# A change to a kernel

A Trainium2 kernel in raw Bass. Each change is traced through the code before it is run; then its result is given, and at the end why.

## The inputs

From the reference program:

~~~python
kernel_name = 'mk_gnn_preln_d2_gnn_r8_8c6726'
~~~

The reference program's inputs, by name, type and shape:

~~~text
x: float32 [6250, 128]
src: int32 [106250]
dst: int32 [106250]
L0_gnn_W: float32 [128, 128]
L0_gnn_b: float32 [128]
L1_gnn_Wq: float32 [128, 128]
L1_gnn_bq: float32 [128]
L1_gnn_Wk: float32 [128, 128]
L1_gnn_bk: float32 [128]
L1_gnn_Wv: float32 [128, 128]
L1_gnn_bv: float32 [128]
L1_gnn_gamma: float32 [128]
L1_gnn_beta: float32 [128]
~~~

## The kernel

This version passes the check below. Parts that the changes do not touch are left out, as marked.

~~~python
import concourse.bass as bass
from concourse import mybir
from contextlib import ExitStack
F32, F16, BF16 = mybir.dt.float32, mybir.dt.float16, mybir.dt.bfloat16
I32, U16 = mybir.dt.int32, mybir.dt.uint16
ALU = mybir.AluOpType
ACT = mybir.ActivationFunctionType
AX = mybir.AxisListType
ds = bass.ds
P = 128
D = 128
HEADS, HD = 8, 16
NODES, EDGES = 6250, 106250
NB = -(-NODES // P)
QUAD = 4
NODE_QUADS = -(-NB // QUAD)
LAST_QUAD = NB - (NODE_QUADS - 1) * QUAD
HALF_QUADS = NODE_QUADS // 2
NT = NODE_QUADS * QUAD
SPAN = 8
GROUPS = 4
# ... lines 22 to 25 left out
LAST_TILE, LAST_FILL = EDGES // P, EDGES % P
# ... lines 27 to 32 left out
RANK_BODIES, RANKS = 5, 2 * -(-NB // 10)
RANK_START = 5
SORT_BODIES = BODIES - RANK_BODIES
SORTS = -(-ET // (SORT_BODIES * GROUPS))
V2S = SORTS - 1
SORT_T = SORTS * GROUPS * SORT_BODIES
PART_BODIES = [SORT_BODIES - SORT_BODIES // 2, SORT_BODIES // 2]
LAST_SORTS = [max(1, min(SORTS, LAST_TILE + 1 - (SORT_T - (GROUPS - k) * SORTS))) for k in range(GROUPS)]
CUT = PART_BODIES[0] * GROUPS * SORTS
PARTS, TILES = [slice(0, CUT), slice(CUT, SORT_T)], [CUT, SORT_T - CUT]
WIDTH = [-(-n // 8) * 8 for n in (NB + CUT, NB + (LAST_TILE + 1 - CUT) + NB)]
QUADS = 4
GROUP = QUAD * QUADS
FETCHED = GROUP - QUAD
PASSES = -(-sum(WIDTH) // FETCHED)
ST = -(-(PASSES + 1) * FETCHED // P) * P
FT = -(-(PASSES + 1) * QUAD // P) * P
WINDOWS = 3
# ... lines 51 to 54 left out
LIN = 16
MID = 255
EPS_H, EPS_OUT, EPS_SUM = 1e-5, 1e-6, 1e-8
def build(nc, x_in, src_in, dst_in, src_by_lane_in, dst_by_lane_in, dst_rows_in, w0_in, b0_in, wqkv_in, bqkv_in, gamma_in, beta_in,
          y_tab, kv_tab, tile_tab, src_tab, low_tab, out):
    ctx = ExitStack()
    def sb(name, shape, dt=F32):
        return ctx.enter_context(nc.sbuf_tensor(name, shape, dt))
    def sem(name):
        return ctx.enter_context(nc.semaphore(name))
# ... lines 65 to 73 left out
    with ctx:
# ... lines 75 to 82 left out
        nbias = sb("nbias", [P, NT])
        iota = sb("iota", [P, 512])
        lane = sb("lane", [P, 1])
        ident = sb("ident", [P, P])
# ... lines 87 to 100 left out
        var_ready, std_done, norm_ready = sem("var_ready"), sem("std_done"), sem("norm_ready")
        pool_step, pool_steps = sem("pool_step"), [0]
# ... lines 103 to 106 left out
        dve, dve_steps = sem("dve"), [0]
        def then(ins):
            dve_steps[0] += 1
            ins.then_inc(dve, 1)
            nc.vector.wait_ge(dve, dve_steps[0])
        def moments(engine, after, eps, part=slice(0, NT)):
            to = lambda t: t[:, part]
            of = lambda n: stats[:, part, n]
# ... lines 115 to 121 left out
        with ExitStack() as c1, nc.Block() as block:
# ... lines 123 to 135 left out
            pos, run, tmp_f, away = (cols[:, n, :] for n in (HI, LO, V2, V1))
            staged = sb1("staged", [P, 4, GROUPS * SORTS])
            minus = sb1("minus", [P, 4, GROUPS * SORTS])
            sbk = sb1("sbk", [P, SORT_T], F16)
# ... lines 140 to 152 left out
            count = sb1("count", [P, 2, NB])
            first = sb1("first", [P, 2, RANK_BODIES * RANKS])
            tiles_i = sb1("tiles_i", [P, 2, NB], I32)
            tiles = sb1("tiles", [P, 2, NB])
# ... lines 157 to 176 left out
            tile_f, first_f = (flat_hi[:, n * 2 * SORT_T:(n + 1) * 2 * SORT_T].bitcast(F32) for n in range(2))
# ... lines 178 to 190 left out
            in_x, in_rest, in_dst, in_lane, in_w = sem("in_x"), sem("in_rest"), sem("in_dst"), sem("in_lane"), sem("in_w")
            iota_ready, const_ready = sem("iota_ready"), sem("const_ready")
            ends_ready, rows_done = sem("ends_ready"), sem("rows_done")
            stats_done = sem("stats_done")
            tiles_deg_done = sem("tiles_deg_done")
            lanes_ready, deg_done = sem("lanes_ready"), sem("deg_done")
            hot_lanes, hot_used = sem("hot_lanes"), sem("hot_used")
            h_done = sem("h_done")
            deg_ready, sdeg_done, y_ready, y_stored, acc_set = (
                sem("deg_ready"), sem("sdeg_done"), sem("y_ready"), sem("y_stored"), sem("acc_set"))
            buckets_ready, below_ready, count_ready, count_done = (
                sem("buckets_ready"), sem("below_ready"), sem("count_ready"), sem("count_done"))
            per_group = lambda name: [sem(f"{name}{k}") for k in range(GROUPS)]
# ... lines 204 to 206 left out
            t_ready = sem("t_ready")
            rel_set, more_rel_set, cols_staged = sem("rel_set"), sem("more_rel_set"), sem("cols_staged")
            more_ready, more_done, more_acc = sem("more_ready"), sem("more_done"), sem("more_acc")
            rank_step, part_done = sem("rank_step"), sem("part_done")
            bucket_hot, off_ready = sem("bucket_hot"), sem("off_ready")
            y_part = lambda n: slice(Y_ENDS[n - 1] if n > 0 else 0, Y_ENDS[n])
            @block.sync
            def _(sp):
                sp.dma_start(dst_c[:, 0:ET], dst_in).then_inc(in_dst, 16)
                sp.dma_start(src_l, src_by_lane_in).then_inc(in_lane, 16)
                sp.dma_start(x[:, :, :], x_in).then_inc(in_x, 16)
                sp.dma_start(src_c[:, 0:ET], src_in).then_inc(in_rest, 16)
                sp.dma_start(dst_l, dst_by_lane_in).then_inc(in_rest, 16)
                sp.dma_start(dst_rows, dst_rows_in).then_inc(in_rest, 16)
                sp.dma_start(w0[:, :], w0_in).then_inc(in_w, 16)
                sp.dma_start(wqkv[:, :], wqkv_in).then_inc(in_w, 16)
                sp.dma_start(b0[:, :], b0_in).then_inc(in_w, 16)
                sp.dma_start(bqkv[:, :], bqkv_in).then_inc(in_w, 16)
                sp.dma_start(gamma[:, :], gamma_in).then_inc(in_w, 16)
                sp.dma_start(beta[:, :], beta_in).then_inc(in_w, 16)
                sp.wait_ge(in_w, 16 * 6)
                sp.wait_ge(const_ready, 1)
# ... lines 229 to 231 left out
                sp.dma_start(by_group[:, :, 0:2 * P], zeros.unsqueeze(1).to_broadcast([P, groups, 2 * P])).then_inc(y_stored, 16)
                sp.dma_start(by_group[:, :, 2 * P:ROW], zeros[:, 0:META].unsqueeze(1).to_broadcast([P, groups, META])).then_inc(y_stored, 16)
                for n in range(Y_PARTS):
                    sp.wait_ge(y_ready, n + 1)
                    part = slice(y_part(n).start, min(y_part(n).stop, NB))
                    sp.dma_start(y_tab.rearrange("(j p) d -> p j d", p=P)[:, part, :], h[:, part, :]).then_inc(y_stored, 16)
                sp.wait_ge(y_stored, 16 * (2 + Y_PARTS))
# ... lines 239 to 260 left out
            def _(v):
                for k in range(GROUPS):
                    v.sem_inc(hot_ready[k], 1)
                    v.sem_inc(hi_ready[k], 1)
                v.sem_inc(acc_done[GROUPS - 2], 1)
                v.sem_inc(rank_step, RANK_START)
                v.sem_inc(hot_lanes, SLOTS)
                v.sem_inc(more_ready, NB)
                v.sem_inc(more_rel_set, NB)
                v.sem_inc(more_acc, NB + 1)
# ... lines 271 to 283 left out
                nc.vector.tensor_scalar(ident[:, :], iota[:, 0:P], lane[:, :], None, ALU.is_equal).then_inc(const_ready, 1)
# ... lines 285 to 299 left out
                nc.vector.tensor_copy(sbk[:, :], tmp_i[:, :]).then_inc(buckets_ready, 1)
# ... lines 301 to 321 left out
                nc.vector.scalar_tensor_tensor(out=nbias[:, :], in0=mean[:, :], scalar=-1.0, in1=rstd[:, :],
                                               op0=ALU.mult, op1=ALU.mult).then_inc(norm_ready, 1)
# ... lines 324 to 331 left out
                nc.vector.tensor_tensor(count[:, :, :], fewer[:, :, 1:NB + 1], fewer[:, :, 0:NB], ALU.subtract).then_inc(count_ready, 1)
                v.wait_ge(sdeg_done, 1)
                then(nc.vector.reciprocal(dinv[:, :], deg[:, :]))
                v.wait_ge(h_done, NODE_QUADS)
                for n in range(Y_PARTS):
                    part = y_part(n)
                    nc.vector.tensor_tensor(h[:, part, :], h[:, part, :],
                                            dinv[:, part].unsqueeze(2).to_broadcast([P, part.stop - part.start, D]), ALU.mult).then_inc(y_ready, 1)
# ... lines 340 to 348 left out
                then(nc.vector.tensor_tensor(row_f[:, 1, :], row_f[:, 1, :], row_f[:, 0, :], ALU.subtract))
                then(nc.vector.tensor_tensor_scan(row_f[:, 2, :], row_f[:, 1, :], zeros_h[0:1, 0:EG], float(NB - 1), ALU.add, ALU.add))
                then(nc.vector.tensor_tensor(row_f[:, 2, :], row_f[:, 2, :], row_f[:, 1, :], ALU.subtract))
                then(nc.vector.tensor_tensor(row_f[:, 2, :], row_f[:, 2, :], row_f[:, 0, :], ALU.subtract))
                then(nc.vector.tensor_copy(more_tab[:, 0:BODIES, 1:GROUPS + 1], by_body[:, 2, :, :]))
                then(nc.vector.tensor_copy(more_tab[:, 1:BODIES + 1, 0], by_body[:, 2, :, GROUPS - 1]))
                then(nc.vector.scalar_tensor_tensor(out=dst_c[:, past], in0=bad[:, :], scalar=16.0, in1=dst_c[:, past],
                                                    op0=ALU.mult, op1=ALU.add))
# ... lines 357 to 360 left out
                flat = lambda t: t[:, :, :].rearrange("p a b -> p (a b)")
                low = fewer[:, 0, 0:NB]
                then(nc.vector.tensor_copy(tiles_i[:, :, :], total))
                then(nc.vector.tensor_scalar(tiles_i[:, 1, :], tiles_i[:, 0, :], P - 1, None, ALU.bitwise_and))
                then(nc.vector.tensor_copy(low, tiles_i[:, 1, :]))
                then(nc.vector.scalar_tensor_tensor(out=tiles_i[:, 1, :], in0=total[:, 1, :], scalar=-1.0, in1=low,
                                                    op0=ALU.add, op1=ALU.add))
# ... lines 368 to 380 stand in the diff
                then(nc.vector.memset(pos, 0.0))
                v.wait_ge(in_rest, 16 * 3)
                then(nc.vector.tensor_scalar(tmp_i[:, :], src_l, P - 1, None, ALU.bitwise_and))
                then(nc.vector.tensor_scalar(cols[:, V1, :], tmp_i[:, :], 1.0, None, ALU.add))
                then(nc.vector.tensor_scalar(tmp_i[:, :], dst_l, 11, None, ALU.arith_shift_right))
                then(nc.vector.scalar_tensor_tensor(out=cols[:, V1, :], in0=tmp_i[:, :], scalar=256.0, in1=cols[:, V1, :],
                                                    op0=ALU.mult, op1=ALU.add))
# ... lines 388 to 392 left out
                def more_hots(i, k, b, more):
                    nc.vector.tensor_scalar(more_rel[:, :], dst_c[:, ds(i * BODY + k * SPAN, SPAN)], base[:, ds(b, 1)], None,
                                            ALU.subtract).then_inc(more_rel_set, 1)
# ... lines 396 to 408 left out
                def relative(i, k, b):
                    nc.vector.tensor_scalar(rel[:, k, :], dst_c[:, ds(i * BODY + k * SPAN, SPAN)], base[:, ds(b, 1)], None,
                                            ALU.subtract).then_inc(rel_set, 1)
# ... lines 412 to 444 left out
                with v.Fori(0, RANK_BODIES) as i:
                    def rank(k, half):
                        begin, end = k * RANKS // GROUPS, (k + 1) * RANKS // GROUPS
                        for n in (range(begin, begin + 1), range(begin + 1, end))[half]:
# ... lines 449 to 451 left out
                            for part in range(2):
                                v.wait_ge(rank_step, done + part - 1)
                                nc.vector.tensor_tensor_scan(ps_run[part][:, 0:TILES[part]], ohb[n % 2][:, PARTS[part]],
                                                             ps_iota[:, P:P + 1].to_broadcast([P, TILES[part]]), first[:, part, ds(b, 1)],
                                                             ALU.add, ALU.add).then_inc(rank_step, 1)
                            for part in range(2):
                                v.wait_ge(rank_step, done + part + 1)
                                v.nop(nofuse=True)
                                nc.vector.copy_predicated(pos[:, PARTS[part]], ohb[n % 2][:, PARTS[part]].bitcast(U16),
                                                          ps_run[part][:, 0:TILES[part]]).then_inc(rank_step, 1)
                    edges(i, rank)
                v.wait_ge(rank_step, RANK_START + 4 * RANK_BODIES * RANKS)
                v.wait_ge(bucket_hot, RANK_BODIES * RANKS + 3)
# ... lines 465 to 478 stand in the diff
                then(nc.vector.tensor_scalar(tile_f, sbk[:, :], float(NB), NOWHERE, ALU.is_ge, ALU.mult))
                then(nc.vector.tensor_tensor(pos, pos, tile_f, ALU.add))
                def take_sorted(part, own, to):
                    v.wait_ge(part_done, part + 1)
                    w = WIDTH[part]
                    then(nc.vector.tensor_copy(tmp_i[:, 0:w], ps_sort[part][0][:, 0:w]))
                    src_i = src_s[:, :].bitcast(I32)
                    if part > 0:
                        nc.vector.tensor_scalar(count[:, 0, :].bitcast(I32), tmp_i[:, 0:NB], 255, None, ALU.bitwise_and)
                    then(nc.vector.tensor_scalar(src_i[:, to], tmp_i[:, own], 255, None, ALU.bitwise_and))
                    then(nc.vector.tensor_scalar(tmp_i[:, 0:w], tmp_i[:, 0:w], 8, None, ALU.arith_shift_right))
                    nc.vector.tensor_copy(src_s[:, to], src_i[:, to])
                    then(nc.vector.scalar_tensor_tensor(out=dst_s[:, to], in0=tmp_i[:, own], scalar=2048.0,
                                                        in1=ps_sort[part][1][:, own], op0=ALU.mult, op1=ALU.add))
                begin = 0
                for part in range(2):
                    def sort_body(n, sorts):
                        def move(k, half):
                            if k == 0 and half == 0:
# ... lines 498 to 501 left out
                                nc.vector.tensor_scalar(minus[:, :, :], part_of, -1.0, None, ALU.mult).then_inc(cols_staged, 1)
# ... lines 503 to 568 left out
            def _(act):
# ... lines 570 to 578 left out
                act.sem_inc(below_ready, 2)
# ... lines 580 to 585 left out
                act.wait_ge(norm_ready, 1)
# ... lines 587 to 595 left out
                for n in range(Y_PARTS):
                    part = y_part(n)
                    act.wait_ge(y_ready, n + 1)
                    nc.scalar.activation(acc[:, part, 0:D], h[:, part, :], ACT.Copy).then_inc(acc_set, 1)
                def set_idx(i, k):
                    nc.scalar.activation(idx[:, k, :], src_c[:, ds(i * BODY + k * SPAN, SPAN)], ACT.Copy).then_inc(idx_set[k], 1)
# ... lines 602 to 607 left out
                def of_bucket(b, slot):
                    act.wait_ge(bucket_hot, b + 1)
                    nc.scalar.activation(off, sbk[:, :], ACT.Abs, bias=iota[:, ds(b, 1)], scale=-1.0).then_inc(off_ready, 1)
                    act.wait_ge(off_ready, b + 1)
                    act.wait_ge(rank_step, b * 4 + (RANK_START - 4))
                    nc.scalar.activation(ohb[slot][:, :], off, ACT.Relu, bias=1.0, scale=-1.0).then_inc(bucket_hot, 1)
                act.sem_inc(bucket_hot, 1)
# ... lines 615 to 621 left out
                for k in range(GROUPS):
                    act.sem_inc(v1_ready[k], 1)
                def values(n, sorts):
                    act.wait_ge(cols_staged, n * 2 + 2)
                    for k in range(GROUPS):
                        act.wait_ge(v1_ready[(k - 2) % GROUPS], n + (1 if k < 2 else 2))
                        for m in range(sorts[k]):
                            last = nc.scalar.activation(sort_t[:, k % 2, m, :], iota_h[:, 0:P], ACT.Abs,
                                                        bias=minus[:, LO, k * SORTS + m:k * SORTS + m + 1])
# ... lines 631 to 633 left out
                        for m in range(sorts[k]):
                            c = k * SORTS + m
                            for to, v in ((sort_v1, V1),) if m < V2S else ((sort_v1, V1), (sort_v2, V2)):
                                last = nc.scalar.activation(to[:, k % 2, m, :], sort_t[:, k % 2, m, :], ACT.Relu,
                                                            bias=staged[:, v, c:c + 1], scale=minus[:, v, c:c + 1])
# ... lines 639 to 644 left out
            def _(pe):
                pe.sem_inc(hot_used, SLOTS)
                for k in range(GROUPS):
                    if k < GROUPS - 1:
                        pe.sem_inc(sum_done[k], 1)
                    pe.sem_inc(moved[k], 1)
                pe.sem_inc(more_done, NB)
# ... lines 652 to 702 left out
                begin = 0
                for part in range(2):
# ... lines 705 to 717 left out
                    with pe.Fori(begin, begin + PART_BODIES[part] - part) as n:
# ... lines 719 to 721 left out
                    begin += PART_BODIES[part]
# ... lines 723 to 727 left out
        src_t = sb("src_t", [P, ST + FT])
        dst_t = sb("dst_t", [P, ST])
        pass_tab = sb("pass_tab", [1, PASSES + 2, GROUP + QUAD], I32)
        with ExitStack() as c3, nc.Block() as block:
            def sb3(name, shape, dt=F32):
                return c3.enter_context(nc.sbuf_tensor(name, shape, dt))
            def ps3(name, shape):
# ... lines 735 to 746 stand in the diff
            fetched_tab, filled_tab, window_tab = tabs[:, 0:ST], tabs[:, ST:ST + FT], tabs[:, ST + FT:ST + 2 * FT]
            rows_of_tiles = by_tile[:, :].rearrange("p (g c) -> p g c", c=ROW)
            filled_dst = hT[:, :, :, :].rearrange("p s k d -> p (s k) d")
            LOW, HIGH, TIDX, NARROW, RANK, BEFORE, MOVE, FILL = range(8)
            slots = sb3("slots", [P, 8, TG])
# ... lines 752 to 754 left out
            fetched = sb3("fetched", [P, 2])
            twelves = sb3("twelves", [1, PASSES])
            ps_t = [ps3(f"ps_t{k}", [P, QUAD, P]) for k in range(2)]
            ps_w = [ps3(f"ps_w{k}", [P, QUAD, D]) for k in range(2)]
            ps_qkv = [ps3(f"ps_qkv{k}", [P, 512]) for k in range(QUAD)]
# ... lines 760 to 767 stand in the diff
                sem("scattered"), sem("slots_in"), sem("slots_turned"), sem("tables_in"))
            halves_made, halves_stored = sem("halves_made"), sem("halves_stored")
# ... lines 770 to 776 stand in the diff
            def pairs(engine, end, pair, stops):
                begin = 0
                for stop in sorted(stops) + [end]:
                    if stop > begin:
                        with engine.Fori(begin, stop) as i:
                            pair(i)
                    stops.get(stop, nothing)()
                    begin = stop
            def quads(engine, step, stops={}):
                def pair(i):
                    for s in range(2):
                        step(i * 2 + s, s, i, QUAD)
                full = NODE_QUADS - 1
                pairs(engine, full // 2, pair, stops)
                for n in range(full - full % 2, full):
                    step(n, n % 2, n // 2, QUAD)
                step(full, full % 2, full // 2, LAST_QUAD)
            def quads_ahead(engine, first, second, stops={}, before_last=nothing):
                def both(n, s, tiles):
                    first(n + 1, 1 - s, tiles)
                    second(n, s, QUAD)
                def pair(i):
                    for s in range(2):
                        both(i * 2 + s, s, QUAD)
                first(0, 0, QUAD)
                full = NODE_QUADS - 2
                pairs(engine, full // 2, pair, stops)
                for n in range(full - full % 2, full):
                    both(n, n % 2, QUAD)
                before_last()
                both(full, full % 2, LAST_QUAD)
                second(full + 1, (full + 1) % 2, LAST_QUAD)
            @block.scalar
            def _(act):
                act.sem_inc(aT_ready, 2)
                act.sem_inc(hT_ready, 2)
                def scale(n, s, tiles):
                    act.wait_ge(a_turned, n + 1)
                    for k in range(tiles):
                        last = nc.scalar.activation(a[:, s, k, :], acc[:, ds(n * QUAD + k, 1), 0:D], ACT.Copy,
                                                    scale=dinv[:, ds(n * QUAD + k, 1)])
                    last.then_inc(a_ready, 1)
                def keep_aT(n, s, tiles):
                    act.wait_ge(a_turned, n + 3)
                    act.wait_ge(w_done, n + 1)
                    nc.scalar.activation(aT[:, s, 0:tiles, :], ps_t[s][:, 0:tiles, :], ACT.Copy).then_inc(aT_ready, 1)
                def deviation(n, part):
                    act.wait_ge(var_ready, norms_before + n + 1)
                    nc.scalar.activation(rstd[:, part], rstd[:, part], ACT.Sqrt).then_inc(std_done, 1)
# ... lines 826 to 840 stand in the diff
                    by_pass = lambda tab, per_pass: tab[:, 0:(PASSES + 1) * per_pass].rearrange("p (i k) -> p i k", k=per_pass)
                    here, ahead = slice(0, PASSES + 1), slice(1, PASSES + 2)
                    act.wait_ge(tables_in, 16 * 3)
                    for to, of in ((pass_tab[:, ahead, 0:QUAD], by_pass(fetched_tab, FETCHED)[:, :, 2 * QUAD:FETCHED]),
                                   (pass_tab[:, ahead, QUAD:2 * QUAD], by_pass(filled_tab, QUAD)),
# ... lines 846 to 848 left out
                        nc.scalar.activation(to, of, ACT.Copy)
                def halve_slots():
                    act.wait_ge(slots_in, 16)
                    nc.scalar.activation(src_h, by_slot[:, :, 0:P], ACT.Copy).then_inc(halves_made, 1)
                    nc.scalar.activation(low_h, by_slot[:, ST // P:(ST + FT) // P, P:2 * P], ACT.Copy).then_inc(halves_made, 1)
# ... lines 854 to 872 stand in the diff
                        last = nc.tensor.transpose(ps_qkv[n][:, k * P:(k + 1) * P], by_tile[:, (n * 4 + k) * P:(n * 4 + k + 1) * P], ident[:, :])
                last.then_inc(tiles_turned, 1)
                def turn(n, s, tiles, rows, ready, kept, turned):
                    pe.wait_ge(ready, n + 1)
                    pe.wait_ge(kept, n + 1)
                    for k in range(tiles):
                        last = nc.tensor.transpose(ps_t[s][:, k, :], rows(n, s, k), ident[:, :])
                    last.then_inc(turned, 1)
                def layer(n, s, tiles):
                    pe.wait_ge(aT_ready, n + 3)
                    pe.wait_ge(x1_done, n + 1)
                    nc.tensor.matmul(ps_w[s][:, 0:tiles, :], ones_b[0:BIAS_ROWS, :], b0_parts[0:BIAS_ROWS, 0:tiles, :], start=True, stop=False)
                    for k in range(tiles):
                        last = nc.tensor.matmul(ps_w[s][:, k, :], aT[:, s, k, :], w0[:, :], start=False, stop=k == tiles - 1)
                    last.then_inc(w_done, 1)
                quads_ahead(pe, lambda n, s, tiles: turn(n, s, tiles, lambda n, s, k: a[:, s, k, :], a_ready, aT_ready, a_turned), layer)
                pe.wait_ge(narrow_ready, 1)
                flat_w = ps_w[0][:, :, :].rearrange("p k d -> p (k d)")
                nc.tensor.matmul(flat_w[:, 0:TG], lower[:, :], slots[:, NARROW, :], start=True, stop=True)
                nc.tensor.matmul(flat_w[:, TG:2 * TG], ones[:, :], slots[:, NARROW, :], start=True, stop=True).then_inc(prefix_done, 1)
                def qkv(n, s, tiles):
                    pe.wait_ge(hT_ready, n + 3)
                    for k in range(tiles):
# ... lines 896 to 909 stand in the diff
                nc.gpsimd.memset(acc[:, half, :], 0.0)
                pool.wait_ge(agg, HALF_QUADS * QUAD)
                moments(nc.gpsimd, pool_then, EPS_H, half).then_inc(var_ready, 1)
                pool.wait_ge(a_ready, NODE_QUADS)
                nc.gpsimd.memset(acc[:, rest, :], 0.0)
# ... lines 915 to 922 left out
                def add_beta(n, s, i, tiles):
                    pool.wait_ge(h2_ready, n + 1)
                    part = ds(n * QUAD, tiles)
                    nc.gpsimd.tensor_tensor(x[:, part, :], x[:, part, :], beta[:, :].unsqueeze(1).to_broadcast([P, tiles, D]),
                                            ALU.add).then_inc(beta_added, 1)
                quads(pool, add_beta)
# ... lines 929 to 935 stand in the diff
                v.wait_ge(tiles_turned, 1)
                for n in range(2):
                    part = slice(n * 4, n * 4 + 4)
                    nc.vector.tensor_copy(src_of[:, part, :], ps_qkv[n][:, :].rearrange("p (g c) -> p g c", c=P))
                    then(nc.vector.tensor_copy(dst_of[:, part, :], ps_qkv[2 + n][:, :].rearrange("p (g c) -> p g c", c=P)))
                nc.vector.memset(pass_tab[:, 0:1, :], 0)
                nc.vector.tensor_reduce(of(HIGH), dst_of, AX.X, ALU.max)
                then(nc.vector.tensor_scalar(filled_dst, src_of, 0.0, float(NT * P * 2), ALU.is_equal, ALU.mult))
                then(nc.vector.tensor_tensor(filled_dst, filled_dst, dst_of, ALU.add))
                then(nc.vector.tensor_reduce(of(LOW), filled_dst, AX.X, ALU.min))
                def add_layer(n, s, tiles):
                    v.wait_ge(w_done, n + 3)
                    part = ds(n * QUAD, tiles)
                    nc.vector.scalar_tensor_tensor(out=x[:, part, :], in0=ps_w[s][:, 0:tiles, :], scalar=0.0, in1=x[:, part, :],
# ... lines 950 to 959 left out
                def normalise(n, part):
                    v.wait_ge(std_done, norms_before + n + 1)
                    then(nc.vector.reciprocal(rstd[:, part], rstd[:, part]))
                    nc.vector.scalar_tensor_tensor(out=nbias[:, part], in0=mean[:, part], scalar=-1.0, in1=rstd[:, part],
                                                   op0=ALU.mult, op1=ALU.mult).then_inc(norm_ready, 1)
# ... lines 965 to 980 left out
                nc.vector.scalar_tensor_tensor(out=of(NARROW), in0=of(HIGH), scalar=float(WINDOWS - 1), in1=of(NARROW),
                                               op0=ALU.is_le, op1=ALU.mult).then_inc(narrow_ready, 1)
# ... lines 983 to 985 left out
                then(nc.vector.tensor_tensor(of(RANK), prefix[:, 0, :], prefix[:, 1, :], ALU.subtract))
                then(nc.vector.tensor_tensor_scan(of(BEFORE), prefix[:, 1, :], of(MOVE), 0.0, ALU.add, ALU.add))
                nc.vector.tensor_scalar(fetched[:, 0:1], slots[:, BEFORE, TG - 1:TG], n_tiles[:, 1:2], None, ALU.min)
                then(nc.vector.tensor_tensor(of(RANK), of(RANK), of(BEFORE), ALU.add))
                nc.vector.tensor_tensor(fetched[:, 1:2], n_tiles[:, 0:1], fetched[:, 0:1], ALU.subtract)
                then(nc.vector.tensor_scalar(of(BEFORE), of(RANK), n_tiles[:, 1:2], None, ALU.min))
                then(nc.vector.tensor_tensor(of(TIDX), of(TIDX), of(BEFORE), ALU.subtract))
                then(nc.vector.tensor_scalar(of(FILL), of(RANK), n_tiles[:, 1:2], None, ALU.is_lt))
                then(nc.vector.tensor_tensor(of(FILL), of(FILL), of(NARROW), ALU.mult))
                then(nc.vector.tensor_tensor(of(RANK), of(RANK), of(TIDX), ALU.subtract))
                then(nc.vector.scalar_tensor_tensor(out=of(RANK), in0=of(RANK), scalar=float(ST), in1=of(FILL), op0=ALU.add, op1=ALU.mult))
                then(nc.vector.tensor_tensor(slot_i[:, :], of(TIDX), of(RANK), ALU.add))
                then(nc.vector.scalar_tensor_tensor(out=of(MOVE), in0=of(LOW), scalar=-float(P), in1=of(FILL), op0=ALU.mult, op1=ALU.mult))
                nc.vector.tensor_copy(rows_of_tiles[:, :, 2 * P].bitcast(I32), bk[:, 0, :])
                nc.vector.tensor_copy(rows_of_tiles[:, :, 2 * P + 1].bitcast(I32), of(LOW))
                nc.vector.memset(rows_of_tiles[:, :, 2 * P + 2:ROW], 0.0)
                nc.vector.tensor_tensor(dst_of, dst_of, of(MOVE).unsqueeze(2).to_broadcast([P, TG, P]), ALU.add).then_inc(slots_ready, 1)
                then(nc.vector.tensor_scalar(twelves[:, :], iota[0:1, 0:PASSES], float(FETCHED), None, ALU.mult))
                then(nc.vector.tensor_scalar(twelves[:, :], twelves[:, :], fetched[0:1, 1:2], None, ALU.is_lt, ALU.add,
# ... lines 1005 to 1023 stand in the diff
                def store(n, s, i, tiles):
                    sp.wait_ge(kv_kept, n * QUAD + QUAD + tiles)
                    part = ds(n * QUAD, tiles)
                    sp.dma_start(kv_tab[ds(n * (QUAD * P), tiles * P), :].rearrange("(k p) d -> p k d", p=P), kv_s[:, part, :])\
                        .then_inc(stored, 16)
                    sp.wait_ge(beta_added, n + 1)
                    sp.dma_start(out[:, part, :], x[:, part, :]).then_inc(stored, 16)
                def load_slots():
                    sp.wait_ge(scattered, 16 * TG)
                    sp.wait_ge(w_done, NODE_QUADS + 2)
                    sp.dma_start(by_slot[:, :, :], tile_tab.rearrange("(g p) c -> p g c", p=P)).then_inc(slots_in, 16)
                    numbers = tile_tab.bitcast(I32)
# ... lines 1036 to 1042 stand in the diff
            def sb4(name, shape, dt=F32):
                return c4.enter_context(nc.sbuf_tensor(name, shape, dt))
            def ps4(name, shape):
                return c4.enter_context(nc.psum_tensor(name, shape, F32))
            idx = sb4("kv_idx", [P, QUADS - 1, QUAD], I32)
# ... lines 1048 to 1051 left out
            from_low, *from_src = (weights[:, n * QUAD * P // 2:(n + 1) * QUAD * P // 2].bitcast(F16) for n in range(3))
# ... lines 1053 to 1062 left out
            per_quad = lambda name, quads=QUADS: [sem(f"kv_{name}{u}") for u in range(quads)]
# ... lines 1064 to 1066 left out
            src_in, off_made, lane_set = [sem(f"kv_src_in{n}") for n in range(2)], sem("kv_off_made"), sem("kv_lane_set")
# ... lines 1068 to 1070 left out
            att_done = sem("att_done")
            tile_added = sem("tile_added")
            low_in, hot_low_ready, fill_done, filled = (
                sem("low_in"), sem("hot_low_ready"), sem("fill_done"), sem("filled"))
# ... lines 1075 to 1084 left out
            def _(sp):
                def load_src(i, u, after=sp.wait_ge):
                    after(off_made, i * QUADS + u + 1)
                    first = i * FETCHED + u * QUAD if u < QUADS - 1 else ST + i * QUAD
                    lanes_of_quad = src_tab[ds(first, QUAD), :].rearrange("k d -> (k d)")
                    sp.dma_start(from_src[u % 2], lanes_of_quad.unsqueeze(0).to_broadcast([P, QUAD * P])).then_inc(src_in[u % 2], 16)
# ... lines 1091 to 1094 left out
                for u in range(QUADS - 1):
                    load_src(passes, u, lambda semaphore, value: wait_positive(sp, semaphore, value))
# ... lines 1097 to 1109 left out
            def _(v):
                for u in range(QUADS):
                    v.sem_inc(msg_ready[u], 1)
                    v.sem_inc(prod_done[u], 1)
                    v.sem_inc(acc_done[u], 1)
# ... lines 1115 to 1125 left out
                def products(i, u):
# ... lines 1127 to 1131 left out
                    nc.vector.tensor_tensor(prod[:, u % 2, :, :], ps_q[u % 2][:, :, :], rows[:, u, :, 0:D],
                                            ALU.mult).then_inc(prod_done[u], 1)
# ... lines 1134 to 1141 left out
                def values(i, u):
                    v.wait_ge(w_ready[u], i + 1)
                    nc.vector.tensor_tensor(
# ... lines 1145 to 1147 left out
                        ALU.mult).then_inc(msg_ready[u], 1)
# ... lines 1149 to 1182 left out
                nc.vector.tensor_scalar(minus_lane[:, :], lane[:, :], -1.0, -1.0, ALU.mult, ALU.add).then_inc(lane_set, 1)
# ... lines 1184 to 1208 left out
            def _(act):
                act.sem_inc(off_made, 2)
                def set_idx(i, u):
                    nc.scalar.activation(idx[:, u, :], dst_t[:, columns(i, u)], ACT.Copy).then_inc(idx_set[u], 1)
                def copy_filled(i, half):
                    act.wait_ge(fill_done, i * QUAD + half * 2 + 2)
                    act.wait_ge(msg_ready[QUADS - 1], i + 1)
                    nc.scalar.activation(rows[:, QUADS - 1, half * 2:half * 2 + 2, :], ps_kv[:, :, :], ACT.Copy).then_inc(filled, 1)
                def distance(i, u):
# ... lines 1218 to 1222 left out
                    nc.scalar.activation(ps_off[:, :], from_src[u % 2], ACT.Abs, bias=minus_lane[:, :]).then_inc(off_made, 1)
                def hot_of_src(i, u):
# ... lines 1225 to 1229 left out
                    nc.scalar.activation(hotT[:, u % 2, :, :], ps_off[:, :].rearrange("p (k d) -> p k d", k=QUAD), ACT.Relu,
                                         bias=1.0, scale=-1.0).then_inc(hotT_ready[u], 1)
# ... lines 1232 to 1260 left out
            def _(pe):
# ... lines 1262 to 1276 left out
                def fill(i, k, low):
                    low = nc.s_assert_within(low, 0, NB - WINDOWS,
# ... lines 1279 to 1298 left out
        with ExitStack() as c5, nc.Block() as block:
            den = c5.enter_context(nc.sbuf_tensor("den", [P, NT, HEADS], F32))
            scaled, summed, agg, first_normed, normed, weighed, stored = (
                sem("scaled"), sem("summed"), sem("agg4"),
                sem("first_normed"), sem("normed"), sem("weighed"), sem("stored"))
            norms_before = 3
# ... lines 1305 to 1307 left out
            def _(v):
                then(nc.vector.tensor_scalar(den[:, :, :], acc[:, :, D:MSG], EPS_SUM, None, ALU.add))
                then(nc.vector.reciprocal(den[:, :, :], den[:, :, :]))
                def divide(n, tiles):
                    part = ds(n * QUAD, tiles)
                    by_head = acc[:, part, 0:D].rearrange("p j (h c) -> p j h c", c=HD)
                    nc.vector.tensor_tensor(by_head, by_head, den[:, part, :].unsqueeze(3).to_broadcast([P, tiles, HEADS, HD]),
                                            ALU.mult).then_inc(scaled, 1)
# ... lines 1316 to 1324 left out
                def normalise(n, part):
                    v.wait_ge(std_done, norms_before + n + 1)
                    then(nc.vector.reciprocal(rstd[:, part], rstd[:, part]))
                    nc.vector.scalar_tensor_tensor(out=nbias[:, part], in0=mean[:, part], scalar=-1.0, in1=rstd[:, part],
                                                   op0=ALU.mult, op1=ALU.mult).then_inc(norm_ready, 1)
# ... lines 1330 to 1340 left out
                def normal(n):
                    j = n * QUAD
                    nc.vector.tensor_scalar(h[:, ds(j, 1), :], h[:, ds(j, 1), :], rstd[:, ds(j, 1)], nbias[:, ds(j, 1)],
                                            ALU.mult, ALU.add).then_inc(first_normed, 1)
                def weigh(n, tiles, first):
# ... lines 1346 to 1350 left out
                    nc.vector.tensor_tensor(h[:, part, :], h[:, part, :], gamma[:, :].unsqueeze(1).to_broadcast([P, tiles, D]),
                                            ALU.mult).then_inc(weighed, 1)
# ... lines 1353 to 1360 left out
                for i in range(HALF_QUADS // 2 - 1):
                    if i == HALF_QUADS // 2 - 2:
                        normalise(1, rest)
                        v.wait_ge(norm_ready, norms_before + 2)
# ... lines 1365 to 1371 left out
            def _(pool):
# ... lines 1373 to 1392 left out
                pool.wait_ge(stored, 16 * NODE_QUADS)
            @block.scalar
            def _(act):
                nc.scalar.activation(warm[:, :], ones[:, 0:1], ACT.Sqrt)
                def deviation(n, part):
                    act.wait_ge(var_ready, norms_before + n + 1)
                    nc.scalar.activation(rstd[:, part], rstd[:, part], ACT.Sqrt).then_inc(std_done, 1)
                    act.wait_ge(norm_ready, norms_before + n + 1)
                def normal(n, tiles):
                    part = ds(n * QUAD, QUAD)
                    for k in tiles:
                        one = slice(k, k + 1)
                        last = nc.scalar.activation(h[:, part, :][:, one, :], h[:, part, :][:, one, :], ACT.Identity,
                                                    bias=nbias[:, part][:, one], scale=rstd[:, part][:, one])
# ... lines 1407 to 1415 left out
def kernel(**inputs):
# ... lines 1417 to 1422 left out
    def by_lane(a, pad):
        a = np.concatenate([a, np.full(P * (LAST_TILE + 1) - EDGES, pad, a.dtype)])
        first, second = a[:P * CUT].reshape(P, CUT), a[P * CUT:].reshape(P, LAST_TILE + 1 - CUT)
# ... lines 1426 to 1453 left out
~~~

## The check

Each version is built for the chip and then run in the instruction-level simulator with its race detector on. The run must end, and the outputs must be finite and agree with the reference within bounds. A version can fail by a data race, a semaphore race, a deadlock, NaN or inf, wrong values, a read of memory that it has not written, or a refusal by the build. The simulator fills memory that was never written with NaN and refuses most reads of bytes that still belong to an earlier tile.

## Change 1, to the kernel above

~~~diff
--- before.py
+++ after.py
@@ -368,13 +368,15 @@
                 then(nc.vector.tensor_scalar(tiles_i[:, 1, :], tiles_i[:, 1, :], float(P - 1), None, ALU.max))
                 then(nc.vector.tensor_scalar(tiles_i[:, :, :], tiles_i[:, :, :], 7, None, ALU.arith_shift_right))
                 then(nc.vector.tensor_copy(tiles[:, :, :], tiles_i[:, :, :]))
+                then(nc.vector.tensor_scalar(count[:, 0, :], tiles[:, 0, :], float(2 ** LIN), None, ALU.mult))
                 then(nc.vector.tensor_tensor_scan(flat(tend), flat(tiles), zeros_h[:, 0:2 * NB], 0.0, ALU.add, ALU.add))
                 then(nc.vector.tensor_tensor(tiles[:, :, :], tend[:, :, :], tiles[:, :, :], ALU.subtract))
                 then(nc.vector.tensor_scalar(tiles[:, 1, :], tiles[:, 1, :], tend[:, 0, NB - 1:NB], None, ALU.subtract))
                 then(nc.vector.tensor_tensor(tiles[:, :, :], tiles[:, :, :], iota[:, 0:NB].unsqueeze(1).to_broadcast([P, 2, NB]), ALU.add))
-                nc.vector.tensor_scalar(count[:, 0, :], low, -1.0, float(P - 1), ALU.mult, ALU.add)
+                then(nc.vector.tensor_scalar(tiles[:, :, :], tiles[:, :, :], float(2 ** LIN + P), -float(MID * 2 ** LIN), ALU.mult, ALU.add))
+                then(nc.vector.tensor_tensor(tiles[:, 0, :], tiles[:, 0, :], count[:, 0, :], ALU.add))
+                nc.vector.memset(count[:, 0, :], -1.0)
                 then(nc.vector.tensor_scalar(count[:, 1, :], low, -1.0, None, ALU.add))
-                then(nc.vector.tensor_scalar(tiles[:, :, :], tiles[:, :, :], float(2 ** LIN + P), -float(MID * 2 ** LIN), ALU.mult, ALU.add))
                 then(nc.vector.tensor_tensor(tiles[:, :, :], tiles[:, :, :], count[:, :, :], ALU.add))
                 then(nc.vector.memset(first[:, :, :], 0.0))
                 then(nc.vector.tensor_tensor(first[:, :, 0:NB], tiles[:, :, :], before, ALU.add))
@@ -465,14 +467,15 @@
                 then(nc.vector.tensor_copy(tmp_i[:, :], pos))
                 lane_of, first_of = run.bitcast(I32), first_f.bitcast(I32)
                 then(nc.vector.tensor_scalar(lane_of, tmp_i[:, :], P - 1, None, ALU.bitwise_and))
-                nc.vector.tensor_scalar(run[:, PARTS[0]], lane_of[:, PARTS[0]], -1.0, float(P - 1), ALU.mult, ALU.add)
-                nc.vector.tensor_copy(run[:, PARTS[1]], lane_of[:, PARTS[1]])
+                nc.vector.tensor_copy(run, lane_of)
                 then(nc.vector.tensor_scalar(first_of, tmp_i[:, :], LIN, None, ALU.arith_shift_right))
                 then(nc.vector.tensor_copy(first_f, first_of))
                 then(nc.vector.tensor_scalar(tmp_i[:, :], tmp_i[:, :], 7, 2 ** (LIN - 7) - 1, ALU.arith_shift_right, ALU.bitwise_and))
                 then(nc.vector.tensor_copy(tile_f, tmp_i[:, :]))
                 then(nc.vector.scalar_tensor_tensor(out=first_f, in0=tile_f, scalar=-float(MID), in1=first_f, op0=ALU.add, op1=ALU.is_equal))
-                then(nc.vector.scalar_tensor_tensor(out=pos, in0=tile_f, scalar=float(NB - 1), in1=sbk[:, :], op0=ALU.add, op1=ALU.subtract))
+                for part in range(2):
+                    then(nc.vector.scalar_tensor_tensor(out=pos[:, PARTS[part]], in0=tile_f[:, PARTS[part]], scalar=float(NB - part),
+                                                        in1=sbk[:, PARTS[part]], op0=ALU.add, op1=ALU.subtract))
                 then(nc.vector.tensor_tensor(tile_f, sbk[:, :], pos, ALU.subtract))
                 then(nc.vector.tensor_tensor(tile_f, tile_f, first_f, ALU.mult))
                 then(nc.vector.tensor_tensor(pos, pos, tile_f, ALU.add))
@@ -735,12 +738,11 @@
                 return c3.enter_context(nc.psum_tensor(name, shape, F32))
             by_slot = sb3("by_slot", [P, (ST + FT) // P, ROW])
             flat_slots = by_slot[:, :, :].rearrange("p g c -> p (g c)")
-            halves = dst_t[:, :].bitcast(F16)
+            halves = src_t[:, 0:ST].bitcast(F16)
             src_h = halves[:, 0:ST + FT].rearrange("p (g c) -> p g c", c=P)
             low_h = halves[:, ST + FT:ST + 2 * FT].rearrange("p (g c) -> p g c", c=P)
             in_quads = lambda t: t.rearrange("p (s k d) -> p s k d", s=2, k=QUAD)
             a, aT = in_quads(flat_slots[:, 0:2 * QUAD * D]), in_quads(flat_slots[:, 2 * QUAD * D:4 * QUAD * D])
-            h2 = in_quads(src_t[:, 0:2 * QUAD * D])
             hT = sb3("hT", [D, 2, QUAD, P])
             TG = ST // P
             tabs = by_tile[0:1, :].bitcast(I32)
@@ -760,8 +762,9 @@
             a_ready, a_turned, aT_ready, w_done, x1_done, agg = (
                 sem("a_ready"), sem("a_turned"), sem("aT_ready"), sem("w_done"), sem("x1_done"), sem("agg"))
             norms_before = 1
-            h2_ready, h2_turned, h2_kept, hT_ready, qkv_done, kv_kept = (
-                sem("h2_ready"), sem("h2_turned"), sem("h2_kept"), sem("hT_ready"), sem("qkv_done"), sem("kv_kept"))
+            h2_ready, h2_turned, hT_ready, qkv_done, kv_kept = (
+                sem("h2_ready"), sem("h2_turned"), sem("hT_ready"), sem("qkv_done"), sem("kv_kept"))
+            slots_kept = sem("slots_kept")
             stored, beta_added = sem("node_rows_stored"), sem("beta_added")
             tiles_turned, narrow_ready, prefix_done, slots_ready, scattered, slots_in, slots_turned, tables_in = (
                 sem("tiles_turned"), sem("narrow_ready"), sem("prefix_done"), sem("slots_ready"),
@@ -770,7 +773,8 @@
             half, rest = slice(0, HALF_QUADS * QUAD), slice(HALF_QUADS * QUAD, NT)
             flat = lambda t: t[:, :, :].rearrange("p k d -> p (k d)")
             dst_banks = [(dst_t[:, 0:512], flat(ps_w[0])), (dst_t[:, 512:ST], flat(ps_w[1]))]
-            src_banks = [(src_t[:, 0:512], ps_qkv[1]), (src_t[:, 512:ST], ps_qkv[2]), (src_t[:, ST:ST + FT], ps_qkv[3])]
+            src_banks = [(src_t[:, 0:512], flat(ps_w[0])), (src_t[:, 512:ST], flat(ps_w[1])), (src_t[:, ST:ST + FT], flat(ps_w[0]))]
+            SLOTS_PAIR = 4
             BIAS_ROWS = 2 * 32 + 1
             REST_PAIR = (HALF_QUADS - 1) // 2
             nothing = lambda: None
@@ -826,15 +830,13 @@
                 quads_ahead(act, scale, keep_aT, before_last=lambda: deviation(0, half))
                 act.wait_ge(norm_ready, norms_before + 1)
                 def normal(n, s, tiles):
-                    act.wait_ge(h2_turned, n + 1)
-                    act.wait_ge(h2_kept, n + 1)
                     for k in range(tiles):
                         j = n * QUAD + k
-                        last = nc.scalar.activation(h2[:, s, k, :], x[:, ds(j, 1), :], ACT.Relu, bias=nbias[:, ds(j, 1)],
+                        last = nc.scalar.activation(h[:, ds(j, 1), :], x[:, ds(j, 1), :], ACT.Relu, bias=nbias[:, ds(j, 1)],
                                                     scale=rstd[:, ds(j, 1)])
                     last.then_inc(h2_ready, 1)
                 def keep_hT(n, s, tiles):
-                    act.wait_ge(h2_turned, n + 3)
+                    act.wait_ge(h2_turned, n + 1)
                     act.wait_ge(qkv_done, n * QUAD + QUAD)
                     nc.scalar.activation(hT[:, s, 0:tiles, :], ps_t[s][:, 0:tiles, :], ACT.Copy).then_inc(hT_ready, 1)
                 def passes_in_order():
@@ -854,19 +856,23 @@
                     act.wait_ge(halves_made, 2)
                     act.dma_start(src_tab.rearrange("(g p) c -> p g c", p=P), src_h).then_inc(halves_stored, 16)
                     act.dma_start(low_tab.rearrange("(g p) c -> p g c", p=P), low_h).then_inc(halves_stored, 16)
+                def keep_slots(begin, banks):
+                    for n, (to, bank) in enumerate(banks):
+                        act.wait_ge(slots_turned, begin + n + 1)
+                        nc.scalar.activation(to, bank[:, 0:to.shape[1]], ACT.Copy).then_inc(slots_kept, 1)
+                def keep_sources():
+                    act.wait_ge(halves_stored, 16 * 2)
+                    keep_slots(2, src_banks[0:2])
                 quads_ahead(act, normal, keep_hT, {REST_PAIR - 1: lambda: deviation(1, rest),
-                                                   REST_PAIR: lambda: act.wait_ge(norm_ready, norms_before + 2)})
-                halve_slots()
-                act.wait_ge(halves_stored, 16 * 2)
-                for n, (to, bank) in enumerate((*dst_banks, *src_banks)):
-                    act.wait_ge(slots_turned, n + 1)
-                    nc.scalar.activation(to, bank[:, 0:to.shape[1]], ACT.Copy)
+                                                   REST_PAIR: lambda: act.wait_ge(norm_ready, norms_before + 2),
+                                                   SLOTS_PAIR: halve_slots, SLOTS_PAIR + 1: lambda: keep_slots(0, dst_banks)},
+                            before_last=keep_sources)
                 passes_in_order()
+                keep_slots(4, src_banks[2:3])
             @block.tensor
             def _(pe):
                 pe.sem_inc(a_turned, 2)
                 pe.sem_inc(w_done, 2)
-                pe.sem_inc(h2_turned, 2)
                 pe.sem_inc(qkv_done, 2 * QUAD)
                 for n in range(4):
                     for k in range(4):
@@ -896,14 +902,18 @@
                         pe.wait_ge(kv_kept, n * QUAD + k + 1)
                         nc.tensor.matmul(ps_qkv[k][:, 0:3 * D], hT[:, s, k, :], wqkv[:, :], start=True, stop=True)\
                             .then_inc(qkv_done, 1)
-                quads_ahead(pe, lambda n, s, tiles: turn(n, s, tiles, lambda n, s, k: h2[:, s, k, :], h2_ready, hT_ready, h2_turned), qkv)
-                pe.wait_ge(slots_in, 16)
-                pe.wait_ge(kv_kept, (NODE_QUADS - 1) * QUAD + QUAD)
-                for of, banks in ((P, dst_banks), (0, src_banks)):
+                def turn_slots(of, first, banks, kept):
+                    pe.wait_ge(slots_in, 16)
                     for n, (to, bank) in enumerate(banks):
+                        if kept > 0:
+                            pe.wait_ge(slots_kept, kept + n)
                         for k in range(to.shape[1] // P):
-                            last = nc.tensor.transpose(bank[:, k * P:(k + 1) * P], by_slot[:, n * 4 + k, of:of + P], ident[:, :])
+                            last = nc.tensor.transpose(bank[:, k * P:(k + 1) * P], by_slot[:, (first + n) * 4 + k, of:of + P], ident[:, :])
                         last.then_inc(slots_turned, 1)
+                quads_ahead(pe, lambda n, s, tiles: turn(n, s, tiles, lambda n, s, k: h[:, ds(n * QUAD + k, 1), :].squeeze(1), h2_ready, hT_ready, h2_turned),
+                            qkv, {SLOTS_PAIR: lambda: turn_slots(P, 0, dst_banks, 0),
+                                  SLOTS_PAIR + 1: lambda: turn_slots(0, 0, src_banks[0:2], 1)})
+                turn_slots(0, 2, src_banks[2:3], 3)
             @block.gpsimd
             def _(pool):
                 pool.wait_ge(a_ready, HALF_QUADS)
@@ -929,7 +939,6 @@
             @block.vector
             def _(v):
                 v.sem_inc(x1_done, 2)
-                v.sem_inc(h2_kept, 2)
                 v.sem_inc(kv_kept, QUAD)
                 of = lambda n: slots[:, n, :]
                 src_of, dst_of = rows_of_tiles[:, :, 0:P], rows_of_tiles[:, :, P:2 * P]
@@ -1005,19 +1014,13 @@
                                              accum_out=fetched[0:1, 0:1]))
                 then(nc.vector.tensor_copy(passes_tab[:, 0:1], fetched[0:1, 0:1]))
                 then(nc.vector.tensor_scalar(passes_tab[:, 1:2], passes_tab[:, 0:1], -1.0, None, ALU.add))
-                def keep_input(n, s):
-                    v.wait_ge(h2_ready, n + 1)
-                    nc.vector.tensor_copy(h[:, ds(n * QUAD, QUAD), :], h2[:, s, :, :]).then_inc(h2_kept, 1)
                 def keep_qkv(n, s, i, tiles):
-                    if not (isinstance(n, int) and n == NODE_QUADS - 1):
-                        keep_input(n + 1, 1 - s)
                     for k in range(tiles):
                         j = n * QUAD + k
                         v.wait_ge(qkv_done, j + 2 * QUAD + 1)
                         nc.vector.tensor_tensor(q[:, ds(j, 1), :], ps_qkv[k][:, 0:D].unsqueeze(1), bqkv[:, 0:D].unsqueeze(1), ALU.add)
                         nc.vector.tensor_tensor(kv_s[:, ds(j, 1), :], ps_qkv[k][:, D:3 * D].unsqueeze(1), bqkv[:, D:3 * D].unsqueeze(1),
                                                 ALU.add).then_inc(kv_kept, 1)
-                keep_input(0, 0)
                 quads(v, keep_qkv, {REST_PAIR - 1: lambda: normalise(1, rest)})
             @block.sync
             def _(sp):
@@ -1036,7 +1039,7 @@
                     for to, of, n in ((fetched_tab, slice(0, ST), 0), (filled_tab, slice(ST, ST + FT), 0), (window_tab, slice(ST, ST + FT), 1)):
                         sp.dma_start(to, numbers[of, 2 * P + n:2 * P + n + 1].rearrange("i c -> c i"),
                                      allow_slow_non_contiguous=True).then_inc(tables_in, 16)
-                quads(sp, store, {REST_PAIR + 2: load_slots})
+                quads(sp, store, {REST_PAIR: load_slots})
                 sp.wait_ge(stored, 16 * 2 * NODE_QUADS)
                 sp.wait_ge(tables_in, 16 * 3)
         with ExitStack() as c4, nc.Block() as block:
~~~

### Trace

1. The hunks in order.
- Hunk 1 (bucket tables): `count[:, 0, :]` first holds tile counts times 2^16, is added into `tiles[:, 0, :]`, then becomes -1.
- Hunk 2 (sort positions): one copy fills `run`, and `pos` is made per part with `NB - part`.
- Hunk 3: `halves` moves from `dst_t` to `src_t[:, 0:ST]`; `h2` goes.
- Hunk 4: `h2_kept` goes; `slots_kept` is new.
- Hunk 5: `src_banks` moves from `ps_qkv[1..3]` to `ps_w[0]`, `ps_w[1]`, `ps_w[0]`; `SLOTS_PAIR = 4`.
- Hunk 6 (ACT): `normal` writes `h`; `keep_hT` waits `h2_turned` at n+1.
- Hunk 7 (ACT and PE start): `keep_slots`, `keep_sources`, new stops at 4 and 5; the two pre-increments of `h2_turned` go.
- Hunk 8 (PE): `turn_slots` at stops 4 and 5 and once after the loop.
- Hunks 9 and 10 (DVE): the `h2_kept` pre-increment and `keep_input` go.
- Hunk 11 (SP): `load_slots` moves from stop 4 to stop 2.

2. Hunk 1. Is `count[:, 0, :]` read before it is rewritten? `then(nc.vector.tensor_tensor(tiles[:, 0, :], tiles[:, 0, :], count[:, 0, :], ALU.add))` waits on `dve` before the memset issues, and the memset is followed by a `then` whose wait covers its own instruction and the memset before it. The memset of row 0 has no increment of its own, but `tensor_tensor(tiles, tiles, count)` comes two instructions later, with the waited `count[:, 1, :]` instruction between. The Trainium skill says that one intervening VectorE operation removed the measured stale read. The removed line for row 0 stood in the same place with the same form. The ordering closes.

3. Hunks 1 and 2, values. Part 0 now adds the bucket's tile count in the 2^16 field, so the field compared with `tile_f - MID` names the end of the bucket rather than its start, and lanes run upward from -1 plus a count. `pos` takes NB in part 0 and NB-1 in part 1, as `NB - part` gives. `total` and `before` are defined in left-out lines, so the exact sums cannot be finished; nothing printed contradicts them. In `run`, the one copy covers both former slices, and the following `then` instructions separate it from its readers.

4. Constants for the node phase. NB = ceil(6250/128) = 49, NODE_QUADS = 13, LAST_QUAD = 1, HALF_QUADS = 6, REST_PAIR = (6-1)//2 = 2. Each `ps_w` tile is 4*128*4 = 2048 bytes a partition, one bank.

5. Hunks 6, 9 and 10. Who frees `h`? `normal` writes each node tile of `h` once, so the slot waits `h2_turned` and `h2_kept` are not needed for reuse. PE turns row n after `h2_ready >= n+1` and `hT_ready >= n+1`; with two pre-increments, n = 2 needs one real `keep_hT`, which frees `ps_t[0]`. `keep_hT` waits `h2_turned >= n+1`, which matches the removal of the two pre-increments: n = 0 needs 1, n = 12 needs 13. The counts agree.

6. Hunk 11. `load_slots` waits `scattered` and `w_done >= NODE_QUADS + 2` = 15, all 13 layers plus two. So `a` and `aT`, which live inside `by_slot`, are no longer read. `slots_in` comes after that wait. The earlier stop changes only when SP waits; the printed lines show no cycle through the stores of the first two pairs.

7. Hunks 7 and 8: where do the stops fall? In `quads_ahead`, `full = NODE_QUADS - 2` = 11 and `pairs(engine, full // 2, pair, stops)` gets end = 5. ACT's stops are {1, 2, 4, 5}; PE's are {4, 5}. In `pairs`, `for stop in sorted(stops) + [end]:` runs over [1, 2, 4, 5, 5] on ACT and [4, 5, 5] on PE. At the first 5, begin = 4, the loop 4..5 is emitted and `stops.get(stop, nothing)()` runs. At the second 5, `if stop > begin` is false, but `stops.get(stop, nothing)()` stands outside that `if` and runs again. So `SLOTS_PAIR + 1` is executed twice on each engine. The former stops 1 and 2 never equalled 5, and `quads` uses end 6 with stops 1 and 2.

8. Following the doubling on PE. Stop 4: `turn_slots(P, 0, dst_banks, 0)` transposes into `ps_w[0]` and `ps_w[1]`; `slots_turned` becomes 1, then 2. First call at 5: `pe.wait_ge(slots_kept, 1)`, source transposes into `ps_w[0]`, `slots_turned` 3; `slots_kept >= 2`, `ps_w[1]`, `slots_turned` 4. Second call: the same waits for 1 and 2, already met, and the same writes again, `slots_turned` 5 and 6.

9. On ACT. First `keep_slots(0, dst_banks)`: waits `slots_turned >= 1`, copies `ps_w[0]` to `dst_t[:, 0:512]`, `slots_kept` 1; waits 2, copies `ps_w[1]`, `slots_kept` 2. Second call: waits 1 and 2 again, already met, reads `ps_w[0]` and `ps_w[1]` again into `dst_t`, `slots_kept` 3 and 4.
Does anything order ACT's second read of `ps_w[0]` against PE's source transposes into it? PE's write needs only `slots_kept >= 1`, given by ACT's first copy. ACT's second read needs only `slots_turned >= 1`, given before those transposes. Neither wait covers the other, so PE writes and ACT reads the same bank and partitions unordered. The Trainium skill says TensorE writing and ScalarE reading one bank and quadrant at the same time is a collision.

10. Consequences beyond that. `keep_sources` waits `slots_turned >= 3`, so it may read `ps_w[0]` while PE's second round rewrites it: another unordered pair. The last `turn_slots(0, 2, ..., 3)` asks `slots_kept >= 3`, already met by the second destination copy, so it may overwrite sources not yet kept; and ACT's last copy waits `slots_turned >= 5`, met by the repeated round, before the fill transposes. Where the second read comes after the rewrite, `dst_t` receives source lanes, so values would be wrong too.

11. Does it hang instead? Every wait asks for 6 or less of `slots_turned` and 3 or less of `slots_kept`, and the doubled calls only raise the counts. Both engines pass. Each of the two semaphores is raised by one engine's ordered instructions, so the memory race is the plainer fault.

12. Hunk 3. `src_h` and `low_h` in `src_t` are sent to DRAM and `keep_sources` waits `halves_stored >= 32` before overwriting `src_t`. That is closed.

13. Weighing. The doubled stop is fixed by the constants when the program is made, and its unordered PSUM pair exists on every schedule. Wrong values are the later result of the same fault. The forecast is a data race on `ps_w[0]` or `ps_w[1]`, between ACT's repeated copy and PE's transposes.

Verdict before the run: it fails with a data race (chance of passing: 4 in 100).

### Result

The version was refused by the build.

~~~text
AssertionError: a register-held lhsT / LDWEIGHTS address is not supported with float32 operands
  line 804, in pair: both(i * 2 + s, s, QUAD)
  line 800, in both: first(n + 1, 1 - s, tiles)
  line 913, in <lambda>: quads_ahead(pe, lambda n, s, tiles: turn(n, s, tiles, lambda n, s, k: h[:, ds(n * QUAD + k, 1), :].squeeze(1), h2_ready, hT_ready, h2_turned),
  line 885, in turn: last = nc.tensor.transpose(ps_t[s][:, k, :], rows(n, s, k), ident[:, :])
~~~

## Trying a fix

The build refuses a float32 stationary operand whose address sits in a register. The message's line 885 is the transpose in `turn`, whose second argument becomes that operand; line 913 is the change's call, which gives it `h[:, ds(n * QUAD + k, 1), :]`. Inside PE's `engine.Fori` over 0 to 4 in `pairs`, n is a register. The removed `h2[:, s, k, :]` used Python integers only, and `first(0, 0, QUAD)` on `h` built. A repair can use constant node numbers on PE. Another staging buffer is hard to place: `src_t` and `dst_t` are overwritten at stops 4 and 5. Unrolling PE's pairs keeps the change. The doubled stop 5, trace step 7, must go too: the list holds it twice, so each stop is taken once.

~~~diff
--- before.py
+++ after.py
@@ -779,8 +779,11 @@
             REST_PAIR = (HALF_QUADS - 1) // 2
             nothing = lambda: None
-            def pairs(engine, end, pair, stops):
+            def pairs(engine, end, pair, stops, unroll=False):
                 begin = 0
-                for stop in sorted(stops) + [end]:
-                    if stop > begin:
+                for stop in sorted(set(stops) | {end}):
+                    if unroll:
+                        for i in range(begin, stop):
+                            pair(i)
+                    elif stop > begin:
                         with engine.Fori(begin, stop) as i:
                             pair(i)
@@ -796,5 +799,5 @@
                     step(n, n % 2, n // 2, QUAD)
                 step(full, full % 2, full // 2, LAST_QUAD)
-            def quads_ahead(engine, first, second, stops={}, before_last=nothing):
+            def quads_ahead(engine, first, second, stops={}, before_last=nothing, unroll=False):
                 def both(n, s, tiles):
                     first(n + 1, 1 - s, tiles)
@@ -805,5 +808,5 @@
                 first(0, 0, QUAD)
                 full = NODE_QUADS - 2
-                pairs(engine, full // 2, pair, stops)
+                pairs(engine, full // 2, pair, stops, unroll)
                 for n in range(full - full % 2, full):
                     both(n, n % 2, QUAD)
@@ -913,5 +916,5 @@
                 quads_ahead(pe, lambda n, s, tiles: turn(n, s, tiles, lambda n, s, k: h[:, ds(n * QUAD + k, 1), :].squeeze(1), h2_ready, hT_ready, h2_turned),
                             qkv, {SLOTS_PAIR: lambda: turn_slots(P, 0, dst_banks, 0),
-                                  SLOTS_PAIR + 1: lambda: turn_slots(0, 0, src_banks[0:2], 1)})
+                                  SLOTS_PAIR + 1: lambda: turn_slots(0, 0, src_banks[0:2], 1)}, unroll=True)
                 turn_slots(0, 2, src_banks[2:3], 3)
             @block.gpsimd
~~~

With n an integer on PE, every row of `h` has a constant address. Stop 5 now runs once, so `slots_turned` reaches 5 and `slots_kept` 5; PE's waits for 1, 2 and 3 and ACT's for 1 to 5 each name the right bank use, with no cycle. The program of PE grows by a few dozen instructions. What remains is the risk in unprinted lines: another user of `h`, or the changed sort values, whose sums look consistent. Chance of passing: 83 in 100.

The patched version passed the check.

The pass confirms that unrolled PE pairs give the transpose constant addresses, and that stops taken once pass the race check; neither hunk was tested alone, and the patched version was not run on a chip. The patch cures the fault and gives up only PE's loop in this pass. "A few dozen instructions" is low: three more pairs make six quads of 15 waits, transposes and matmuls, about ninety.

## Why change 1 failed

The Trainium skill's TensorE page says a transpose is a matmul computing `in.T @ identity`, so the data rows are the stationary side, `lhsT`. That a float32 stationary operand needs an address known at build time comes from the build's message. Before the change only the Python integers `s` and `k` indexed those rows, which kept the address fixed even inside the loop.

On a chip. The build refuses this version, so no program exists and nothing reaches a chip.

The trace in hindsight. Step 5 left out the deciding test. It asked who frees `h` and counted `h2_ready`, `hT_ready` and `h2_turned`, but did not test the new operand for its engine: it took the move from `h2` to `h` as a matter of lifetimes only. The printed `both(i * 2 + s, s, QUAD)` under `engine.Fori`, set beside the old `h2[:, s, k, :]`, showed the difference. Step 13 then forecast a race in a program that is never built.

The second fault, in steps 7 to 9, holds by the code: the end 5 stands twice in the list of stops, and the repeated calls leave a PSUM read and a PSUM write unordered. No run showed that race, because the build stopped first. The patched version takes each stop once, so its pass does not test the doubled calls.

Step 10 is wrong in one clause: PE's last `turn_slots` cannot overwrite sources not yet kept. ACT issues `keep_sources` before `normal` for quad 12, and PE reaches that call only after `turn` has waited for `h2_ready` at 13, so the copies of the sources come first.

To carry over. When a change gives TensorE a new float32 stationary operand, the `lhsT` of a matmul or the data of a transpose, check whether its address depends on a register, such as the loop register of a `Fori`; the build refuses such an operand.
